# A change to a kernel

A Trainium2 kernel in raw Bass. Each change is traced through the code before it is run; then its result is given, and at the end why.

## The inputs

From the reference program:

~~~python
kernel_name = 'mk_xattn_ffn_d1_seqx_r4_1ac5d1'
~~~

The reference program's inputs, by name, type and shape:

~~~text
x: float32 [8, 256, 512]
ctx_2048: float32 [8, 256, 512]
_lenS2: int32 [8]
L0_xattn_w_q: float32 [512, 512]
L0_xattn_b_q: float32 [512]
L0_xattn_w_k: float32 [512, 512]
L0_xattn_b_k: float32 [512]
L0_xattn_w_v: float32 [512, 512]
L0_xattn_b_v: float32 [512]
L0_xattn_w_k_img: float32 [512, 512]
L0_xattn_b_k_img: float32 [512]
L0_xattn_w_v_img: float32 [512, 512]
L0_xattn_b_v_img: float32 [512]
L0_xattn_w_o: float32 [512, 512]
L0_xattn_b_o: float32 [512]
L0_xattn_g_q: float32 [512]
L0_xattn_g_k: float32 [512]
L0_xattn_g_k_img: float32 [512]
L0_ffn_router_weight: float32 [8, 512]
L0_ffn_router_bias: float32 [8]
L0_ffn_gate_up_proj: float32 [8, 512, 1024]
L0_ffn_gate_up_proj_bias: float32 [8, 1024]
L0_ffn_down_proj: float32 [8, 512, 512]
L0_ffn_down_proj_bias: float32 [8, 512]
~~~

## The kernel

This version passes the check below. Parts that the changes do not touch are left out, as marked.

~~~python
from contextlib import ExitStack
import numpy as np
import concourse.bass as bass
from concourse import mybir
F32 = mybir.dt.float32
F32R = mybir.dt.float32r
BF16 = mybir.dt.bfloat16
U32 = mybir.dt.uint32
I32 = mybir.dt.int32
ALU = mybir.AluOpType
ACT = mybir.ActivationFunctionType
AX = mybir.AxisListType.X
B = 8
S = 256
D = 512
NH = 16
HD = 32
C = 4
NE = 8
T = 2048
LN_EPS = 1e-5
RMS_EPS = 1e-6
SCALE = 1.0 / float(np.sqrt(np.float32(HD)))
ALPHA = 1.702
LIMIT = 7.0
# ... lines 26 to 30 left out
GW = 2048
DW = 2056
def program(nc, x, ctxT, wqkvo, bias, bd3, rwT, wga, wgb, wd, cst, cm, out):
    qs = [nc.dram_tensor(f"qs{b}", (2, HD, NH * S), F32, kind="Internal").ap() for b in range(B)]
    ks = [nc.dram_tensor(f"ks{b}", (2, HD, NH * S), F32, kind="Internal").ap() for b in range(B)]
    vs = [nc.dram_tensor(f"vs{b}", (128, 2 * D), F32, kind="Internal").ap() for b in range(B)]
    hb = nc.dram_tensor("hb", (T, RW), F32, kind="Internal").ap()
    slot = nc.dram_tensor("slot", ((TR + 1) * 128, 1), F32, kind="Internal").ap()
    with ExitStack() as top:
# ... lines 40 to 44 left out
        def op(eng, fn, *waits):
            count[eng] += 1
            queues[eng].append((fn, [w for w in waits if w is not None], done[eng], 1))
            return (done[eng], count[eng])
        def pe(fn, *waits):
            return op("tensor", fn, *waits)
        def dve(fn, *waits):
            return op("vector", fn, *waits)
        def act(fn, *waits):
            return op("scalar", fn, *waits)
        def pool(fn, *waits):
            return op("gpsimd", fn, *waits)
        def dma(eng, key, fn, *waits):
            if key not in dsem:
                dsem[key] = top.enter_context(nc.semaphore(f"d_{key}"))
                dcount[key] = 0
            dcount[key] += 16
            queues[eng].append((fn, [w for w in waits if w is not None], dsem[key], 16))
            return (dsem[key], dcount[key])
        def load(key, dst, src, *waits, eng="sync"):
            return dma(eng, key, lambda e: e.dma_start(dst, src), *waits)
        def sb(ctx, name, shape, dt=F32):
            return ctx.enter_context(nc.sbuf_tensor(name, shape, dt))
        bank = [top.enter_context(nc.psum_tensor(f"bank{i}", [128, 512], F32)) for i in range(8)]
        free = [[] for _ in range(8)]
# ... lines 70 to 75 left out
        half = sb(top, "half", [128, 2])
        run = sb(top, "run", [128, NE])
        rw = sb(top, "rw", [128, C * NE])
        t_id = load("cst", ident[:], cst[0])
        t_cm = load("cm", cmt[:], cm)
        t_tr = load("tri", cstt[:, 0:128], cst[1])
        t_rw = load("rw", rw[:], rwT)
# ... lines 83 to 85 left out
        t_half = dve(lambda e: e.memset(half[:], -0.5))
# ... lines 87 to 96 left out
        SPT = cmt[:, 60:61]
        SPR = cmt[:, 61:62]
        skips = sb(top, "skips", [128, TR + 1])
# ... lines 100 to 105 stand in the diff
                last = None
                for c in range(n):
                    for j, (a, b) in enumerate(((lh[c], rh[c]), (lh[c], rl[c]), (ll[c], rh[c]))):
# ... lines 109 to 111 left out
        def transposes(o, src, n, np_=128, w=128):
            def emit(e):
                for k in range(n):
                    last = nc.tensor.transpose(o[:, k * np_:(k + 1) * np_], src[:, k * w:(k + 1) * w],
# ... lines 116 to 118 left out
        def split_psum(hi, lo, src, ready, *waits):
            th = act(lambda e: e.activation(hi, src, ACT.Copy), ready, *waits)
            tl = dve(lambda e: e.tensor_tensor(lo, src, hi.bitcast(F32), ALU.subtract), th)
            return th, tl
        v_out = [None] * B
        q_out = [None] * B
        k_out = [None] * B
        wo_ctx = ExitStack()
        whi3 = sb(wo_ctx, "wohi", [128, C * D], F32R)
        wlo3 = sb(wo_ctx, "wolo", [128, C * D], F32R)
        bo = sb(wo_ctx, "bo", [128, D])
        bdh = sb(wo_ctx, "bdh", [24, D], F32R)
        bds = sb(wo_ctx, "bds", [24, D], F32R)
        with ExitStack() as ctx:
            WH = [sb(ctx, f"wh{i}", [128, C * D], F32R) for i in range(3)] + [whi3]
            WL = [sb(ctx, f"wl{i}", [128, C * D], F32R) for i in range(3)] + [wlo3]
            wraw = [sb(ctx, f"wraw{i}", [128, C * D]) for i in range(2)]
            bi = [sb(ctx, f"bi{i}", [128, D]) for i in range(5)]
            bdr = sb(ctx, "bdr", [24, D])
            bdl = sb(ctx, "bdl", [24, D])
            xt = [sb(ctx, f"xt{i}", [128, 2, D]) for i in range(2)]
            st6 = sb(ctx, "st6", [128, 2, 6])
            mv = sb(ctx, "mv", [128, 2, 2])
            ve = sb(ctx, "ve", [128, 2])
            rs = sb(ctx, "rs", [128, 2])
            hn = [sb(ctx, f"hn{i}", [128, D]) for i in range(2)]
            hth = [sb(ctx, f"hth{i}", [128, C, S], F32R) for i in range(2)]
            htl = [sb(ctx, f"htl{i}", [128, C, S], F32R) for i in range(2)]
# ... lines 147 to 149 left out
            pf = [sb(ctx, f"pf{i}", [128, D]) for i in range(4)]
            sqj = sb(ctx, "sqj", [128, D])
            ss = [sb(ctx, f"ss{i}", [128, 1]) for i in range(4)]
            sr = [sb(ctx, f"sr{i}", [128, 1]) for i in range(4)]
            qth = [sb(ctx, f"qth{i}", [128, C, S], F32R) for i in range(2)]
            qtl = [sb(ctx, f"qtl{i}", [128, C, S], F32R) for i in range(2)]
            vt = [sb(ctx, f"vt{i}", [128, 2 * D]) for i in range(2)]
# ... lines 157 to 160 left out
            ht_free = [None, None]
            ct_free = [None, None]
            hn_free = [None, None]
            def load_batch(b):
                p = b % 2
                x_in[b] = load(f"x{p}", xt[p][:], x[b * S:(b + 1) * S, :].rearrange("(t p) d -> p t d", p=128), x_free[p])
                c_in[b] = load(f"c{p}", cr[p][:], ctxT[b], *c_free[p])
            load_batch(0)
            b_in = None
            w_t = {}
            def load_w(i, p, *waits):
                return load(f"w{p}", wraw[p][:], wqkvo[i], *waits)
            def split_w(i, p, ready):
                th = act(lambda e: e.activation(WH[i][:], wraw[p][:], ACT.Copy), ready)
                tl = dve(lambda e: e.tensor_tensor(WL[i][:], wraw[p][:], WH[i][:].bitcast(F32), ALU.subtract), th)
                w_t[i] = (th, tl)
                return tl
            w0 = load_w(0, 0)
            w1 = load_w(1, 1)
            for i, dst in enumerate(bi):
                b_in = load("bi", dst[:], bias[i])
            b_in = load("bi", bo[:], bias[5])
            t_bd = load("bd", bdr[:], bd3)
            load_batch(1)
            ht_t = {}
# ... lines 186 to 193 left out
            def layer_norm(b):
                p = b % 2
                for t in range(2):
                    s_ = dve(lambda e, t=t: e.bn_stats(st6[:, t, :], xt[p][:, t, :]), x_in[b], ln_free[0])
# ... lines 198 to 223 stand in the diff
                tl = dve(lambda e: e.tensor_tensor(ctl[p][:], cr[p][:], cth[p][:].bitcast(F32), ALU.subtract), th)
# ... lines 225 to 238 stand in the diff
                tm = dve(lambda e: e.tensor_scalar(bdl[:], bdl[:], ML, None, ALU.mult), tl, t_cm)
                return dve(lambda e: e.scalar_tensor_tensor(out=bds[:], in0=bdh[:].bitcast(F32), scalar=MH, in1=bdl[:],
                                                            op0=ALU.mult, op1=ALU.add), tm)
            pf_free = [None] * 4
            qt_free = [None, None]
            vt_free = [None, None]
            units = 0
            def project(b, kind, t):
                nonlocal units
                p = b % 2
                k = mbank()
                if kind == 0:
                    lh = [hth[p][:, c, t * 128:(t + 1) * 128] for c in range(C)]
                    ll = [htl[p][:, c, t * 128:(t + 1) * 128] for c in range(C)]
                    ready = ht_t[b]
                else:
                    lh = [cth[p][:, c * S + t * 128:c * S + (t + 1) * 128] for c in range(C)]
                    ll = [ctl[p][:, c * S + t * 128:c * S + (t + 1) * 128] for c in range(C)]
                    ready = ct_t[b]
# ... lines 258 to 288 stand in the diff
                    for h4 in range(4):
                        o = dst[n].rearrange("d (h m) -> d h m", h=4)[:, h4, :]
                        i = tile[32 * h4:32 * h4 + 32, :, :].bitcast(F32).rearrange("p c n -> p (c n)")
                        z = load(f"s{kind}", o, i, tok)
# ... lines 293 to 327 stand in the diff
            qst = [sb(ctx, f"qst{i}", [128, NH, S], F32R) for i in range(3)]
            kst = [sb(ctx, f"kst{i}", [128, NH, S], F32R) for i in range(3)]
            vb = [sb(ctx, f"vb{i}", [128, 2 * D]) for i in range(3)]
            mx = [sb(ctx, f"mx{i}", [128, 2, NH]) for i in range(2)]
            nm = [sb(ctx, f"nm{i}", [8, 2, 128]) for i in range(2)]
            pt = [sb(ctx, f"pt{i}", [128, 512]) for i in range(6)]
# ... lines 334 to 349 stand in the diff
            ixf = sb(ctx, "ixf", [128, 2, 8])
            oht = sb(ctx, "oht", [128, 2, 2, NE])
            dd = sb(ctx, "dd", [128, 2])
# ... lines 353 to 364 left out
            ob = [sb(ctx, f"ob{i}", [128, D]) for i in range(2)]
            st_in = {}
            st_free = [over_a, over_a, over_a]
            v_in = {}
            one_t = []
            for i in range(3):
                one_t.append(dve(lambda e, i=i: e.memset(kst[i][96:97, :, :].bitcast(F32), 1.0), *(over_a if i == 0 else ())))
            def load_stacks(b):
                i = b % 3
                w = list(st_free[i])
                for n, (dst, src, tok, part) in enumerate(((qst, qs, q_out, (0, 0, 1)), (kst, ks, k_out, (0, 1, 0)))):
                    for quad, plane in enumerate(part):
                        st_in[b] = load(f"st{i}", dst[i][32 * quad:32 * quad + 32, :, :].bitcast(F32)
                                        .rearrange("p h n -> p (h n)"), src[b][plane], tok[b], *w)
                v_in[b] = load(f"vb{i}", vb[i][:], vs[b], v_out[b], *w)
            mx_t = {}
            nm_t = {}
            m_in = {}
            mx_free = [over_a, over_a]
            def head(b, cb, h4):
                return h4 * 4 + cb
            def score_max(b, n):
                cb, h4 = divmod(n, 4)
                s_ = head(b, cb, h4)
                i = b % 3
                k = n % 2
                def emit(e):
                    for t in range(2):
                        last = nc.tensor.matmul(bank[k][:, t * 256:(t + 1) * 256],
                                                qst[i][0:96, s_, t * 128:(t + 1) * 128], kst[i][0:96, s_, :],
# ... lines 395 to 404 stand in the diff
                    for t in range(2):
                        last = nc.tensor.transpose(bank[k][0:8, t * 128:(t + 1) * 128],
                                                   mx[b % 2][:, t, 8 * half_:8 * half_ + 8], ident[:])
                    return last
                g = pe(emit, mx_t[(b, half_)], *free[k])
                if half_:
                    mx_free[b % 2] = [g]
                a_ = act(lambda e: e.activation(nm[half_][:].rearrange("h t n -> h (t n)"), bank[k][0:8, 0:256],
                                                ACT.Copy, scale=-1.0), g, m_in.get((b - 1, half_)))
                free[k] = [a_]
                row = qst[b % 3][96:97, :, :].bitcast(F32).rearrange("p (h c) n -> p c h n", c=4)
                for j in range(2):
                    m_in[(b, half_)] = load(f"m{half_}", row[:, 2 * half_ + j, :, :],
                                            nm[half_][4 * j:4 * j + 4, :, :].rearrange("h t n -> h (t n)"), a_)
# ... lines 419 to 421 left out
            def probs(b, n):
                cb, h4 = divmod(n, 4)
                s_ = head(b, cb, h4)
# ... lines 425 to 428 left out
                def emit(e):
                    for t in range(2):
                        last = nc.tensor.matmul(bank[k][:, t * 256:(t + 1) * 256],
                                                kst[i][0:97, s_, t * 128:(t + 1) * 128], qst[i][0:97, s_, :],
                                                start=True, stop=True)
                    return last
                g = pe(emit, st_in[b], m_in[(b, n // 8)], one_t[2], *free[k])
                a_ = act(lambda e: e.activation(pt[u][:], bank[k][:], ACT.Exp, scale=SCALE), g, pt_free[u])
                free[k] = [a_]
                pt_t[(b, n)] = (u, a_)
                return g
            o_t = {}
            of_free = [None, None]
            o_free = [None, None]
            gn = [0]
            def values(b, g4):
# ... lines 445 to 447 left out
                us = [pt_t[(b, 4 * g4 + j)] for j in range(4)]
                def emit(e):
                    for half_ in range(2):
                        for t in range(2):
                            for j in range(4):
                                lhs = onef[:] if half_ else vb[b % 3][:, t * D + g4 * 128 + 32 * j:t * D + g4 * 128 + 32 * j + 32]
                                last = nc.tensor.matmul(bank[k][32 * j:32 * j + 32, half_ * 256:half_ * 256 + 256], lhs,
                                                        pt[us[j][0]][:, t * 256:(t + 1) * 256],
                                                        start=(t == 0), stop=(t == 1))
                    return last
# ... lines 458 to 471 stand in the diff
            hr_free = [None, None]
            x2_t = {}
            h2_t = {}
            ob_free = [None, None]
            base_out = []
# ... lines 477 to 506 stand in the diff
                g = pe(transposes(bank[k], hr[t], 4), h2_t[(b, t)], *free[k])
                a_ = act(lambda e: e.activation(h2t[:], bank[k][:], ACT.Copy), g, h2t_free[0])
                free[k] = [a_]
                h2t_t[0] = a_
            h2t_t = [None]
            def router(b, t):
                k = 6
                def emit(e):
                    for c in range(C):
                        last = nc.tensor.matmul(bank[k][:, t * 8:t * 8 + 8], h2t[:, c * 128:(c + 1) * 128],
                                                rw[:, c * NE:(c + 1) * NE], start=(c == 0), stop=(c == C - 1))
                    return last
                g = pe(emit, h2t_t[0], t_rw, *free[k])
                h2t_free[0] = g
                free[k] = [g]
# ... lines 522 to 525 left out
            def choose(b):
                k2 = 6
                c_ = dve(lambda e: e.tensor_tensor(lg[:].rearrange("p t e -> p (t e)"), bank[k2][:, 0:16], RB, ALU.add),
                         lg_t[(b, 0)], lg_t[(b, 1)])
                free[k2] = [c_]
                for t in range(2):
                    m_ = dve(lambda e, t=t: e.max(m8[:, t, :], lg[:, t, :]), c_)
                d_ = dve(lambda e: e.tensor_tensor(dd[:], m8[:, :, 1], m8[:, :, 0], ALU.subtract), m_)
                e_ = act(lambda e: e.activation(ee[:], dd[:], ACT.Exp), d_)
                for t in range(2):
                    i_ = dve(lambda e, t=t: e.max_index(ix[:, t, :], m8[:, t, :], lg[:, t, :]), m_)
                f_ = dve(lambda e: e.tensor_copy(ixf[:], ix[:]), i_)
# ... lines 538 to 543 stand in the diff
                for t in range(2):
                    a_ = dve(lambda e, t=t: e.tensor_scalar(tmp8[:, t, :], oht[:, t, 0, :], wa[:, t:t + 1], None, ALU.mult), w_)
                for t in range(2):
                    y_ = dve(lambda e, t=t: e.scalar_tensor_tensor(out=hr[t][:, 512:520], in0=oht[:, t, 1, :],
                                                                   scalar=wb[:, t:t + 1], in1=tmp8[:, t, :],
                                                                   op0=ALU.mult, op1=ALU.add), a_, w2_, *([hr_free[t]]))
                for t in range(2):
                    z_ = dve(lambda e, t=t: e.tensor_copy(sc3[:, t, 0, :].bitcast(F32R), hr[t][:, 512:520]), y_, s3_free[0])
# ... lines 552 to 561 stand in the diff
                    nc.tensor.matmul(r[:, 0:8], tri[:], M[:, 0, :], start=True, stop=True)
                    nc.tensor.matmul(r[:, 8:16], tri[:], M[:, 1, :], start=True, stop=False)
                    nc.tensor.matmul(r[:, 8:16], ones[:], M[:, 0, :], start=False, stop=True)
                    nc.tensor.matmul(r[:, 16:24], ones[:], M[:, 0, :], start=True, stop=False)
# ... lines 566 to 571 stand in the diff
                run_t[0] = n_
                free[k] = [n_]
                q_ = dve(lambda e: e.tensor_tensor(pr[:], oht[:], pos[:].unsqueeze(2).to_broadcast([128, 2, 2, NE]), ALU.mult), p_)
                r_ = dve(lambda e: e.tensor_reduce(sl[:], pr[:].rearrange("p t j e -> p (t j) e"), AX, ALU.add), q_)
                i_ = dve(lambda e: e.tensor_copy(si[b % 2][:], sl[:]), r_, si_free[b % 2])
                for t in range(2):
                    for j in range(2):
                        n = 2 * t + j
                        z = dma("gpsimd", f"sc{b % 2}", lambda e, n=n, t=t: e.indirect_dma_start(
                            slot, bass.IndirectOffsetOnAxis(ap=si[b % 2][:, n:n + 1], axis=0),
                            TOK[:, 2 * b + t:2 * b + t + 1], None), i_, t_slot)
# ... lines 583 to 589 stand in the diff
                        last = nc.tensor.transpose(bank[k][0:24, t * 128:(t + 1) * 128],
                                                   sc3[:, t, :, :].rearrange("p a e -> p (a e)"), ident[:])
                    return last
                g = pe(emit, z2, *free[k])
# ... lines 594 to 624 stand in the diff
                            gv = values(bD, 3)
                            if bD + 3 < B:
                                st_free[bD % 3] = [gv]
# ... lines 628 to 651 stand in the diff
        with ExitStack() as ctx:
            raw = [sb(ctx, f"raw{i}", [128, DW]) for i in range(3)]
            wh = [sb(ctx, f"eh{i}", [128, 3, GW], F32R) for i in range(2)]
# ... lines 655 to 657 left out
            xh = [sb(ctx, f"xh{i}", [128, C, S], F32R) for i in range(2)]
            xl = [sb(ctx, f"xl{i}", [128, C, S], F32R) for i in range(2)]
            ga = [sb(ctx, f"ga{i}", [128, S]) for i in range(3)]
            up = [sb(ctx, f"up{i}", [128, S]) for i in range(3)]
            sg = [sb(ctx, f"sg{i}", [128, S]) for i in range(3)]
            ah = [sb(ctx, f"ah{i}", [128, C, S], F32R) for i in range(2)]
            al = [sb(ctx, f"al{i}", [128, C, S], F32R) for i in range(2)]
            ys = [sb(ctx, f"ys{i}", [128, D]) for i in range(2)]
# ... lines 666 to 742 left out
            def fetch_w(i, part):
                src = (wga, wgb, wd)[part]
# ... lines 745 to 749 left out
            def split_high(i, part):
                p = i % 2
                th = act(lambda e: e.activation(wh[p][:, part, :], raw[part][:, 0:GW], ACT.Copy), w_in[(i, part)],
                         wh_free[p][part])
                w_hi[(i, part)] = th
            def split_low(i, part):
                p = i % 2
                th = w_hi[(i, part)]
                if part == 1:
                    tb = dve(lambda e: e.tensor_copy(gb[p][:], raw[1][:, GW:DW]), w_in[(i, 1)], *(gb_free[p] or ()))
                tl = dve(lambda e: e.tensor_tensor(wl[p][:, part, :], raw[part][:, 0:GW], wh[p][:, part, :].bitcast(F32),
# ... lines 761 to 770 left out
            def turn_x(i):
                p = i % 2
                for r in range(2):
                    k = 4 + r
                    g = pe(transposes(bank[k], xs[p][:, r, :], 4), xs_in[i], *free[k])
                    th, tl = split_psum(xh[p][:, :, r * 128:(r + 1) * 128], xl[p][:, :, r * 128:(r + 1) * 128],
                                        bank[k][:].rearrange("p (c n) -> p c n", c=4), g, xh_free[p])
                    free[k] = [th, tl]
                a_ = dve(lambda e: e.tensor_tensor(pw[:], xs[p][:, :, 512:520],
# ... lines 780 to 789 left out
            def gate_up(i, m):
# ... lines 791 to 794 left out
                def emit(e):
                    for h in range(2):
                        o = bank[k][:, h * 256:(h + 1) * 256]
                        for c in range(C):
                            off = (c % 2) * 1024 + h * 512 + m * 128
                            lh = wh[p][:, c // 2, off:off + 128]
                            ll = wl[p][:, c // 2, off:off + 128]
# ... lines 802 to 818 left out
            def activate(n):
# ... lines 820 to 828 left out
                z_ = dve(lambda e: e.tensor_tensor(sg[q][:], up[q][:], sg[q][:], ALU.mult), y_, s_)
# ... lines 830 to 902 left out
        def drive(name):
            def body(e):
                seen = {}
                for fn, waits, sem, n in queues[name]:
# ... lines 907 to 910 left out
                    if fn is not None:
                        fn(e).then_inc(sem, n)
# ... lines 913 to 936 left out
def kernel(**inputs):
# ... lines 938 to 965 left out
    args = [nc.dram_tensor(k, v.shape, _mybir.dt.from_np(v.dtype), kind="ExternalInput").ap() for k, v in arrays.items()]
    args.append(nc.dram_tensor("out_0", (T, D), _mybir.dt.float32, kind="ExternalOutput").ap())
# ... lines 968 to 970 left out
~~~

## The check

Each version is built for the chip and then run in the instruction-level simulator with its race detector on. The run must end, and the outputs must be finite and agree with the reference within bounds. A version can fail by a data race, a semaphore race, a deadlock, NaN or inf, wrong values, a read of memory that it has not written, or a refusal by the build. The simulator fills memory that was never written with NaN and refuses most reads of bytes that still belong to an earlier tile.

## Change 1, to the kernel above

~~~diff
--- before.py
+++ after.py
@@ -100,6 +100,14 @@
         t_skip = pool(lambda e: e.memset(skips[:], float(SKIP)))
         t_slot = load("slot", slot.rearrange("(p n) o -> p (n o)", p=128), skips[:], t_skip)
         t_run = dve(lambda e: e.tensor_copy(run[:], EBASE), t_cm)
+        agenda = {}
+        now = [0]
+        def after(n, fn):
+            agenda.setdefault(now[0] + n, []).append(fn)
+        def step_on():
+            now[0] += 1
+            for fn in agenda.pop(now[0], []):
+                fn()
         def mm3(o, lh, ll, rh, rl):
             def emit(e):
                 n = len(lh)
@@ -198,26 +206,36 @@
                 for t in range(2):
                     a_ = dve(lambda e, t=t: e.bn_aggr(mv[:, t, :], st6[:, t, :]), s_)
                 v_ = dve(lambda e: e.tensor_scalar(ve[:], mv[:, :, 1], LN_EPS, None, ALU.add), a_)
-                r_ = pool(lambda e: e.tensor_tensor(rs[:], ve[:], half[:], ALU.pow), v_, t_half)
+                ln_r[0] = pool(lambda e: e.tensor_tensor(rs[:], ve[:], half[:], ALU.pow), v_, t_half)
+            def ln_scale(b):
+                p = b % 2
                 for t in range(2):
                     n_ = dve(lambda e, t=t: e.tensor_scalar(hn[t][:], xt[p][:, t, :], mv[:, t, 0:1], rs[:, t:t + 1],
-                                                            ALU.subtract, ALU.mult), r_, hn_free[t])
+                                                            ALU.subtract, ALU.mult), ln_r[0], hn_free[t])
                     ln_t[(b, t)] = n_
                 ln_free[0] = n_
                 x_free[p] = n_
+            ln_r = [None]
             ln_free = [None]
             ln_t = {}
             def ln_transposes(b):
                 p = b % 2
+                turned = []
                 for t in range(2):
                     k = tbank()
                     g = pe(transposes(bank[k], hn[t], 4), ln_t[(b, t)], t_id, *free[k])
                     hn_free[t] = g
-                    src = bank[k][:].rearrange("p (c n) -> p c n", c=4)
-                    th, tl = split_psum(hth[p][:, :, t * 128:(t + 1) * 128], htl[p][:, :, t * 128:(t + 1) * 128],
-                                        src, g, ht_free[p])
-                    free[k] = [th, tl]
-                ht_t[b] = (th, tl)
+                    turned.append((k, g))
+                def evacuate():
+                    for t, (k, g) in enumerate(turned):
+                        src = bank[k][:].rearrange("p (c n) -> p c n", c=4)
+                        th, tl = split_psum(hth[p][:, :, t * 128:(t + 1) * 128], htl[p][:, :, t * 128:(t + 1) * 128],
+                                            src, g, ht_free[p])
+                        free[k] = [th, tl]
+                    ht_t[b] = (th, tl)
+                for k, g in turned:
+                    free[k] = None
+                return evacuate
             def ctx_split(b):
                 p = b % 2
                 th = act(lambda e: e.activation(cth[p][:], cr[p][:], ACT.Copy), c_in[b], ct_free[p])
@@ -225,14 +243,14 @@
                 ct_t[b] = (th, tl)
                 c_free[p] = [th, tl]
             layer_norm(0)
+            ln_scale(0)
             ctx_split(0)
             r0 = split_w(0, 0, w0)
             w2 = load_w(2, 0, r0)
             r1 = split_w(1, 1, w1)
             w3 = load_w(3, 1, r1)
-            ln_transposes(0)
+            ln_transposes(0)()
             r2 = split_w(2, 0, w2)
-            later = [lambda: split_w(3, 1, w3)]
             def bd_split():
                 th = act(lambda e: e.activation(bdh[:], bdr[:], ACT.Copy), t_bd)
                 tl = dve(lambda e: e.tensor_tensor(bdl[:], bdr[:], bdh[:].bitcast(F32), ALU.subtract), th)
@@ -258,31 +276,47 @@
                 rh = [WH[kind][:, c * D:(c + 1) * D] for c in range(C)]
                 rl = [WL[kind][:, c * D:(c + 1) * D] for c in range(C)]
                 g = pe(mm3(bank[k][:], lh, ll, rh, rl), *ready, *w_t[kind], *free[k])
+                if t == 1 and kind == 0:
+                    ht_free[p] = g
+                if t == 1 and kind == 2:
+                    ct_free[p] = g
                 if kind == 2:
-                    a = dve(lambda e: e.tensor_tensor(vt[p][:, t * D:(t + 1) * D], bank[k][:], bi[2][:], ALU.add),
-                            g, b_in, vt_free[p])
-                    free[k] = [a]
-                    return g, a
+                    def bias_v():
+                        a = dve(lambda e: e.tensor_tensor(vt[p][:, t * D:(t + 1) * D], bank[k][:], bi[2][:], ALU.add),
+                                g, b_in, vt_free[p])
+                        free[k] = [a]
+                        if t == 1:
+                            vt_free[p] = v_out[b] = load(f"v{p}", vs[b], vt[p][:], a)
+                    after(1, bias_v)
+                    return
                 u = units % 4
                 units += 1
-                a = dve(lambda e: e.tensor_tensor(pf[u][:], bank[k][:], bi[kind][:], ALU.add), g, b_in, pf_free[u])
-                free[k] = [a]
-                s_ = act(lambda e: e.activation(sqj[:], pf[u][:], ACT.Square, accum_out=ss[u][:]), a)
-                m_ = dve(lambda e: e.tensor_scalar(ss[u][:], ss[u][:], 1.0 / D, RMS_EPS, ALU.mult, ALU.add), s_)
-                r_ = pool(lambda e: e.tensor_tensor(sr[u][:], ss[u][:], half[:, 0:1], ALU.pow), m_, t_half)
-                return g, (u, r_)
-            def normalise(kind, u, r_):
-                return dve(lambda e: e.scalar_tensor_tensor(out=pf[u][:], in0=pf[u][:], scalar=sr[u][:, 0:1],
-                                                            in1=bi[3 + kind][:], op0=ALU.mult, op1=ALU.mult), r_)
+                def bias():
+                    a = dve(lambda e: e.tensor_tensor(pf[u][:], bank[k][:], bi[kind][:], ALU.add), g, b_in, pf_free[u])
+                    free[k] = [a]
+                    s_ = act(lambda e: e.activation(sqj[:], pf[u][:], ACT.Square, accum_out=ss[u][:]), a)
+                    def root():
+                        m_ = dve(lambda e: e.tensor_scalar(ss[u][:], ss[u][:], 1.0 / D, RMS_EPS, ALU.mult, ALU.add), s_)
+                        r_ = pool(lambda e: e.tensor_tensor(sr[u][:], ss[u][:], half[:, 0:1], ALU.pow), m_, t_half)
+                        after(1, lambda: normalise(b, kind, t, u, r_))
+                    after(1, root)
+                after(1, bias)
+            def normalise(b, kind, t, u, r_):
+                n_ = dve(lambda e: e.scalar_tensor_tensor(out=pf[u][:], in0=pf[u][:], scalar=sr[u][:, 0:1],
+                                                          in1=bi[3 + kind][:], op0=ALU.mult, op1=ALU.mult), r_)
+                after(1, lambda: to_heads(b, kind, t, u, n_))
             def to_heads(b, kind, t, u, n_):
                 k = tbank()
                 g = pe(transposes(bank[k], pf[u], 4), n_, *free[k])
                 pf_free[u] = g
                 src = bank[k][:].rearrange("p (c n) -> p c n", c=4)
-                th, tl = split_psum(qth[kind][:, :, t * 128:(t + 1) * 128], qtl[kind][:, :, t * 128:(t + 1) * 128],
-                                    src, g, qt_free[kind])
-                free[k] = [th, tl]
-                return th, tl
+                def evacuate():
+                    th, tl = split_psum(qth[kind][:, :, t * 128:(t + 1) * 128], qtl[kind][:, :, t * 128:(t + 1) * 128],
+                                        src, g, qt_free[kind])
+                    free[k] = [th, tl]
+                    if t == 1:
+                        store_heads(b, kind, th, tl)
+                after(1, evacuate)
             def store_heads(b, kind, th, tl):
                 dst = (qs if kind == 0 else ks)[b]
                 for n, (tile, tok) in enumerate(((qth[kind], th), (qtl[kind], tl))):
@@ -293,35 +327,24 @@
                 qt_free[kind] = z
                 (q_out if kind == 0 else k_out)[b] = z
             for b in range(B):
-                p = b % 2
-                if 0 < b and b + 1 < B:
-                    load_batch(b + 1)
-                _, q0 = project(b, 0, 0)
-                _, k0 = project(b, 1, 0)
-                nq0 = normalise(0, *q0)
-                if b + 1 < B:
-                    layer_norm(b + 1)
-                _, _ = project(b, 2, 0)
-                nk0 = normalise(1, *k0)
-                to_heads(b, 0, 0, q0[0], nq0)
-                gq, q1 = project(b, 0, 1)
-                ht_free[p] = gq
-                to_heads(b, 1, 0, k0[0], nk0)
-                _, k1 = project(b, 1, 1)
-                nq1 = normalise(0, *q1)
-                if b + 1 < B:
-                    ln_transposes(b + 1)
-                gv, vv = project(b, 2, 1)
-                ct_free[p] = gv
-                vt_free[p] = v_out[b] = load(f"v{p}", vs[b], vt[p][:], vv)
-                nk1 = normalise(1, *k1)
-                store_heads(b, 0, *to_heads(b, 0, 1, q1[0], nq1))
-                if b + 1 < B:
-                    ctx_split(b + 1)
-                store_heads(b, 1, *to_heads(b, 1, 1, k1[0], nk1))
-                if b == 0:
-                    later[0]()
-                    t_bds = bd_split()
+                for n, (kind, t) in enumerate(((0, 0), (1, 0), (2, 0), (0, 1), (1, 1), (2, 1))):
+                    step_on()
+                    project(b, kind, t)
+                    if b + 1 < B:
+                        if n == 0 and b > 0:
+                            load_batch(b + 1)
+                        elif n == 1:
+                            layer_norm(b + 1)
+                        elif n == 2:
+                            ln_scale(b + 1)
+                            ctx_split(b + 1)
+                        elif n == 3:
+                            after(1, ln_transposes(b + 1))
+                    if b == 0 and n == 4:
+                        split_w(3, 1, w3)
+                        t_bds = bd_split()
+            for _ in range(6):
+                step_on()
             over_a = [(done[n], count[n]) for n in ("tensor", "vector", "scalar", "gpsimd")] + \
                      [(dsem[k], dcount[k]) for k in ("s0", "s1", "v0", "v1")]
         with ExitStack() as ctx:
@@ -334,16 +357,16 @@
             rec = [sb(ctx, f"rec{i}", [128, S]) for i in range(1)]
             of = [sb(ctx, f"of{i}", [128, S]) for i in range(2)]
             oh_ = [sb(ctx, f"oh{i}", [128, C, S], F32R) for i in range(2)]
-            ol_ = [sb(ctx, f"ol{i}", [128, C, S], F32R) for i in range(1)]
+            ol_ = [sb(ctx, f"ol{i}", [128, C, S], F32R) for i in range(2)]
             xb = [sb(ctx, f"xb{i}", [128, D]) for i in range(2)]
             hr = [sb(ctx, f"hr{i}", [128, RW]) for i in range(2)]
             h2t = sb(ctx, "h2t", [128, 512])
             st6B = sb(ctx, "st6b", [128, 6])
-            mvB = sb(ctx, "mvb", [128, 2])
-            veB = sb(ctx, "veb", [128, 1])
-            rsB = sb(ctx, "rsb", [128, 1])
-            nmB = sb(ctx, "nmb", [128, 1])
-            nm_free = [None]
+            mvB = [sb(ctx, f"mvb{i}", [128, 2]) for i in range(2)]
+            veB = [sb(ctx, f"veb{i}", [128, 1]) for i in range(2)]
+            rsB = [sb(ctx, f"rsb{i}", [128, 1]) for i in range(2)]
+            nmB = [sb(ctx, f"nmb{i}", [128, 1]) for i in range(2)]
+            nm_free = [None, None]
             lg = sb(ctx, "lg", [128, 2, NE])
             m8 = sb(ctx, "m8", [128, 2, 8])
             ix = sb(ctx, "ix", [128, 2, 8], U32)
@@ -395,10 +418,12 @@
                                                 start=True, stop=True)
                     return last
                 g = pe(emit, st_in[b], *free[k])
-                d_ = dve(lambda e: e.tensor_reduce(mx[b % 2][:, :, n], bank[k][:].rearrange("p (t n) -> p t n", t=2),
-                                                   AX, ALU.max), g, *mx_free[b % 2])
-                free[k] = [d_]
-                mx_t[(b, n // 8)] = d_
+                def reduce():
+                    d_ = dve(lambda e: e.tensor_reduce(mx[b % 2][:, :, n], bank[k][:].rearrange("p (t n) -> p t n", t=2),
+                                                       AX, ALU.max), g, *mx_free[b % 2])
+                    free[k] = [d_]
+                    mx_t[(b, n // 8)] = d_
+                after(1, reduce)
             def send_max(b, half_):
                 k = 7
                 def emit(e):
@@ -458,14 +483,16 @@
                 g = pe(emit, *[u[1] for u in us], v_in[b], t_onef, *free[k])
                 for u in us:
                     pt_free[u[0]] = g
-                r_ = dve(lambda e: e.reciprocal(rec[0][:], bank[k][:, 256:512]), g)
-                m_ = dve(lambda e: e.tensor_tensor(of[f][:], bank[k][:, 0:256], rec[0][:], ALU.mult), r_, of_free[f])
-                free[k] = [m_]
-                h_ = act(lambda e: e.activation(oh_[b % 2][:, g4, :], of[f][:], ACT.Copy), m_, o_free[b % 2])
-                l_ = pool(lambda e: e.tensor_tensor(ol_[0][:, g4, :], of[f][:], oh_[b % 2][:, g4, :].bitcast(F32),
-                                                    ALU.subtract), h_, o_free[(b + 1) % 2])
-                of_free[f] = l_
-                o_t[b] = (h_, l_)
+                def finish():
+                    r_ = dve(lambda e: e.reciprocal(rec[0][:], bank[k][:, 256:512]), g)
+                    m_ = dve(lambda e: e.tensor_tensor(of[f][:], bank[k][:, 0:256], rec[0][:], ALU.mult), r_, of_free[f])
+                    free[k] = [m_]
+                    h_ = act(lambda e: e.activation(oh_[b % 2][:, g4, :], of[f][:], ACT.Copy), m_, o_free[b % 2])
+                    l_ = pool(lambda e: e.tensor_tensor(ol_[b % 2][:, g4, :], of[f][:], oh_[b % 2][:, g4, :].bitcast(F32),
+                                                        ALU.subtract), h_, o_free[b % 2])
+                    of_free[f] = l_
+                    o_t[b] = (h_, l_)
+                after(1, finish)
                 return g
             xb_free = [None, None]
             xb_in = {}
@@ -477,30 +504,35 @@
             lg_t = {}
             def load_x(b):
                 for t in range(2):
-                    xb_in[(b, t)] = load(f"xb{t}", xb[t][:], x[b * S + t * 128:b * S + (t + 1) * 128, :], xb_free[t],
-                                         *(over_a if b == 0 else ()))
+                    z = load(f"xb{t}", xb[t][:], x[b * S + t * 128:b * S + (t + 1) * 128, :], xb_free[t],
+                             *(over_a if b == 0 else ()))
+                    xb_in[(b, t)] = pool(lambda e, t=t: e.tensor_tensor(xb[t][:], xb[t][:], bo[:], ALU.add), z, b_in)
             def out_project(b, t):
                 k = 6 + t
                 lh = [oh_[b % 2][:, c, t * 128:(t + 1) * 128] for c in range(C)]
-                ll = [ol_[0][:, c, t * 128:(t + 1) * 128] for c in range(C)]
+                ll = [ol_[b % 2][:, c, t * 128:(t + 1) * 128] for c in range(C)]
                 rh = [whi3[:, c * D:(c + 1) * D] for c in range(C)]
                 rl = [wlo3[:, c * D:(c + 1) * D] for c in range(C)]
                 g = pe(mm3(bank[k][:], lh, ll, rh, rl), *o_t[b], *w_t[3], *free[k])
                 if t == 1:
                     o_free[b % 2] = g
-                p_ = pool(lambda e: e.tensor_tensor(xb[t][:], xb[t][:], bo[:], ALU.add), xb_in[(b, t)], b_in)
-                a_ = dve(lambda e: e.tensor_tensor(xb[t][:], bank[k][:], xb[t][:], ALU.add), g, p_)
-                free[k] = [a_]
-                s_ = dve(lambda e: e.bn_stats(st6B[:], xb[t][:]), a_)
-                s_ = dve(lambda e: e.bn_aggr(mvB[:], st6B[:]), s_)
-                v_ = dve(lambda e: e.tensor_scalar(veB[:], mvB[:, 1:2], LN_EPS, None, ALU.add), s_)
-                r_ = pool(lambda e: e.tensor_tensor(rsB[:], veB[:], half[:, 0:1], ALU.pow), v_, nm_free[0])
-                n_ = dve(lambda e: e.tensor_scalar(nmB[:], mvB[:, 0:1], rsB[:, 0:1], -1.0, ALU.mult, ALU.mult), r_, nm_free[0])
-                h_ = act(lambda e: e.activation(hr[t][:, 0:512], xb[t][:], ACT.Identity, scale=rsB[:, 0:1],
-                                                bias=nmB[:, 0:1]), n_, hr_free[t])
-                nm_free[0] = h_
-                x2_t[(b, t)] = a_
-                h2_t[(b, t)] = h_
+                free[k] = None
+                def residual():
+                    a_ = dve(lambda e: e.tensor_tensor(xb[t][:], bank[k][:], xb[t][:], ALU.add), g, xb_in[(b, t)])
+                    free[k] = [a_]
+                    s_ = dve(lambda e: e.bn_stats(st6B[:], xb[t][:]), a_)
+                    s_ = dve(lambda e: e.bn_aggr(mvB[t][:], st6B[:]), s_, nm_free[t])
+                    v_ = dve(lambda e: e.tensor_scalar(veB[t][:], mvB[t][:, 1:2], LN_EPS, None, ALU.add), s_)
+                    r_ = pool(lambda e: e.tensor_tensor(rsB[t][:], veB[t][:], half[:, 0:1], ALU.pow), v_, nm_free[t])
+                    def scale():
+                        n_ = dve(lambda e: e.tensor_scalar(nmB[t][:], mvB[t][:, 0:1], rsB[t][:, 0:1], -1.0,
+                                                           ALU.mult, ALU.mult), r_, nm_free[t])
+                        h_ = act(lambda e: e.activation(hr[t][:, 0:512], xb[t][:], ACT.Identity, scale=rsB[t][:, 0:1],
+                                                        bias=nmB[t][:, 0:1]), n_, hr_free[t])
+                        nm_free[t] = h_
+                        h2_t[(b, t)] = h_
+                    after(2, scale)
+                after(1, residual)
             h2t_free = [None]
             def router_turn(b, t):
                 k = 7
@@ -538,6 +570,8 @@
                 o_ = dve(lambda e: e.tensor_tensor(oht[:], IOTA, ixf[:, :, 0:2].unsqueeze(3).to_broadcast([128, 2, 2, NE]),
                                                    ALU.is_equal), f_)
                 M_ = dve(lambda e: e.tensor_tensor(M[:], oht[:, :, 0, :], oht[:, :, 1, :], ALU.add), o_, rk[0])
+                return M_, e_, o_
+            def weigh(b, e_, o_):
                 s_ = dve(lambda e: e.tensor_scalar(se[:], ee[:], 1.0, None, ALU.add), e_)
                 w_ = dve(lambda e: e.reciprocal(wa[:], se[:]), s_)
                 w2_ = dve(lambda e: e.tensor_tensor(wb[:], ee[:], wa[:], ALU.mult), w_)
@@ -552,10 +586,10 @@
                 for t in range(2):
                     z1 = dve(lambda e, t=t: e.tensor_copy(sc3[:, t, 1, :], sc3[:, t, 0, :]), z_)
                     z2 = dve(lambda e, t=t: e.tensor_tensor(sc3[:, t, 2, :], hr[t][:, 512:520], sc3[:, t, 0, :], ALU.subtract), z_)
-                return M_, y_, z2
+                return y_, z2
             s3_free = [None]
             s3t_free = [None]
-            def rank(b, M_, y_, z2):
+            def rank(b, M_):
                 k = 7
                 def emit(e):
                     r = bank[k]
@@ -566,6 +600,10 @@
                     return nc.tensor.matmul(r[:, 16:24], ones[:], M[:, 1, :], start=False, stop=True)
                 g = pe(emit, M_, t_tri, t_ones, *free[k])
                 rk[0] = g
+                free[k] = None
+                return g
+            def place(b, g, y_):
+                k = 7
                 p_ = dve(lambda e: e.tensor_tensor(pos[:], bank[k][:, 0:16].rearrange("p (t e) -> p t e", t=2),
                                                    run[:].unsqueeze(1).to_broadcast([128, 2, NE]), ALU.add), g, t_run, run_t[0])
                 n_ = dve(lambda e: e.tensor_tensor(run[:], bank[k][:, 16:24], run[:], ALU.add), p_)
@@ -583,7 +621,7 @@
                     hr_free[t] = load(f"hr{t}", hb[b * S + t * 128:b * S + (t + 1) * 128, :], hr[t][:], y_)
                 si_free[b % 2] = z
             run_t = [None]
-            def add_bias(b, z2):
+            def turn_scores(b, z2):
                 k = 6
                 def emit(e):
                     for t in range(2):
@@ -594,31 +632,44 @@
                 s3_free[0] = g
                 a_ = act(lambda e: e.activation(s3t[:], bank[k][0:24, 0:256], ACT.Copy), g, s3t_free[0])
                 free[k] = [a_]
+                return a_
+            def add_bias(b, a_):
+                gs = []
                 for t in range(2):
                     k = 7 - t
                     g = pe(lambda e, t=t, k=k: nc.tensor.matmul(bank[k][:], s3t[:, t * 128:(t + 1) * 128], bds[:],
                                                                 start=True, stop=True), a_, t_bds, *free[k])
-                    d_ = dve(lambda e, t=t, k=k: e.tensor_tensor(ob[t][:], bank[k][:], xb[t][:], ALU.add), g, ob_free[t])
-                    free[k] = [d_]
-                    xb_free[t] = d_
-                    ob_free[t] = load(f"ob{t}", out[b * S + t * 128:b * S + (t + 1) * 128, :], ob[t][:], d_)
+                    free[k] = None
+                    gs.append(g)
                 s3t_free[0] = g
-                base_out.append(ob_free[0])
-                base_out.append(ob_free[1])
+                def store():
+                    for t in range(2):
+                        k = 7 - t
+                        d_ = dve(lambda e, t=t, k=k: e.tensor_tensor(ob[t][:], bank[k][:], xb[t][:], ALU.add), gs[t], ob_free[t])
+                        free[k] = [d_]
+                        xb_free[t] = d_
+                        ob_free[t] = load(f"ob{t}", out[b * S + t * 128:b * S + (t + 1) * 128, :], ob[t][:], d_)
+                    base_out.append(ob_free[0])
+                    base_out.append(ob_free[1])
+                    if b + 1 < B:
+                        load_x(b + 1)
+                after(1, store)
             load_stacks(0)
             load_x(0)
             load_stacks(1)
             load_stacks(2)
+            keep = {}
             for step in range(-1, B + 1):
                 bB, bC, bD = step + 1, step, step - 1
                 for n in range(NH):
+                    step_on()
                     if bB < B:
                         score_max(bB, n)
-                        if n == 9:
+                        if n == 10:
                             send_max(bB, 0)
                     if 0 <= bC < B:
                         probs(bC, n)
-                        if n == 1:
+                        if n == 2:
                             send_max(bC, 1)
                     if 0 <= bD:
                         if n == 1:
@@ -628,24 +679,29 @@
                                 load_stacks(bD + 3)
                         elif n == 4:
                             out_project(bD, 0)
-                        elif n == 5:
+                        elif n == 6:
                             out_project(bD, 1)
-                        elif n == 7:
+                        elif n == 8:
                             router_turn(bD, 0)
-                        elif n == 8:
+                        elif n == 9:
                             router(bD, 0)
+                        elif n == 10:
                             router_turn(bD, 1)
-                        elif n == 10:
+                        elif n == 11:
                             router(bD, 1)
-                            M_, y_, z2 = choose(bD)
                         elif n == 12:
-                            rank(bD, M_, y_, z2)
+                            M_, e_, o_ = choose(bD)
+                        elif n == 13:
+                            keep["g"] = rank(bD, M_)
+                            keep["y"], keep["z"] = weigh(bD, e_, o_)
                         elif n == 14:
-                            add_bias(bD, z2)
-                            if bD + 1 < B:
-                                load_x(bD + 1)
+                            place(bD, keep["g"], keep["y"])
+                            keep["a"] = turn_scores(bD, keep["z"])
+                        elif n == 15:
+                            add_bias(bD, keep["a"])
                     if 0 <= bC < B and n >= 5 and n % 4 == 1:
                         values(bC, n // 4 - 1)
+            step_on()
             over_b = [(done[n], count[n]) for n in ("tensor", "vector", "scalar", "gpsimd")] + base_out[-2:] + \
                      [(dsem[k], dcount[k]) for k in ("sc0", "sc1", "hr0", "hr1")]
         wo_ctx.close()
~~~

### Trace

1. The hunks in order.
   - Hunk 1 adds `agenda`, `now`, `after`, `step_on`.
   - Hunk 2 splits `layer_norm` into `layer_norm` and `ln_scale` (`mv`, `rs`, `hn`), and makes `ln_transposes` return `evacuate` (tbank banks, `hth`, `htl`, `free[k] = None`).
   - Hunk 3 fits the prologue to this and drops `later`.
   - Hunk 4 turns `project`, `normalise` and `to_heads` into deferred stages (`pf`, `ss`, `sr`, `vt`, `qth`, `qtl`, `ht_free`, `ct_free`).
   - Hunk 5 is the new batch loop and six drain steps before `over_a`.
   - Hunk 6 doubles `ol_`, `mvB`, `veB`, `rsB`, `nmB`.
   - Hunk 7 defers the `mx` reduction (banks 0, 1).
   - Hunk 8 defers the finish of `values` (`rec`, `of`, `oh_`, `ol_`).
   - Hunk 9 moves the `bo` add into `load_x` and splits `out_project` (banks 6, 7).
   - Hunks 10 to 13 split `choose`/`weigh`, `rank`/`place`, `turn_scores`/`add_bias`/`store`.
   - Hunks 14 and 15 restate the step table and add a last `step_on()`.

2. Can the deferral deadlock? `op` and `dma` return a count only when the instruction is queued, and every wait uses a returned token. Each wait therefore points to an instruction created earlier, and each queue keeps creation order. No cycle can form. What remains is a token read too early (stale, absent or `None`).

3. The agenda. `step_on` increments `now[0]`, pops that list and runs it. A callback calling `after(1, ...)` writes into the list for `now[0]+1`, not the popped one. Closures take `b, kind, t, u, k, g` from their own function's frame, so the outer loop's reuse of `n, t, b` does not reach them.

4. Phase A, unit (b,0,0) at step s: `bias` s+1, `root` s+2, `normalise` s+3, `to_heads` s+4, `evacuate` s+5. Unit (b,0,1) projects at s+3 and evacuates at s+8, where `store_heads` sets `qt_free[0]`. The next batch's (0,0) evacuates at s+11 and reads the new `qt_free[0]`. Kind 1 is shifted by one. `pf[0]` is used again by the unit at s+6, whose `bias` runs at s+7; `pf_free[0]` was set at s+4. `pf[2]`: project s+3, `to_heads` s+7, next bias s+10. `ss[u]` and `sr[u]` are protected through the same chain: the PE transpose waited on `n_`, which waited on `r_`.

5. V path. Project at n=2 gives `bias_v` at n=3; n=5 gives `bias_v` at the next batch's n=0, where `vt_free[p]` and `v_out[b]` are set. `vt[p]` is rewritten two batches later. `mbank` banks: `free[k]` is refreshed by the `step_on` before the next `project`, so even immediate reuse sees it.

6. LayerNorm. `layer_norm(b+1)` at n=1 waits `ln_free[0]`, the last reader of `mv` and `rs`. `ln_scale` at n=2 waits `ln_r[0]` and `hn_free[t]`, set by the previous `ln_transposes`. `ht_free[p]` comes from `project(b,0,1)`, the last reader of `hth[p]`, and the other parity is being written. `ctx_split(b+1)` at n=2 writes parity (b+1)%2 and waits `ct_free` from `project(b-1,2,1)`. `load_batch(b+1)` at n=0 finds `x_free` and `c_free` set during batch b-2.

7. Does `free[k] = None` meet a `*free[k]`? In phase A, `ln_transposes(b+1)` takes two tbank banks at n=3 and its evacuation is last in the list for n=4. `to_heads(b,0,0)` was registered for n=4 earlier (by `normalise` in `step_on` of n=3), so it takes a third bank while the first two are still `None`. With three or more tbank banks it is fine: the calls run n=1, n=2, n=3 twice, n=4, n=5, and each bank is evacuated a step later. With two banks, unpacking `None` would stop the build. The lines of `tbank` are left out, so its width is not shown. It is recorded as the one open dependency.

8. Drain. The last kind-1 unit projects one step before the last, so its evacuation comes four steps after the last loop step; six are given. `over_a` is then taken after all stores, with s0, s1, v0, v1 counted, and no `None` stays.

9. Banks 0 and 1. `score_max(b,n)` at n, `reduce` at n+1, bank reuse at n+2. `send_max(bB,0)` at n=10 needs `mx_t[(b,0)]` from n=7, set finally at n=8. `send_max(bC,1)` at n=2 needs n=15's reduction, set at the next n=0. DVE is strict FIFO, and the waited count is that of the last reduction. `probs(bC,8)` first needs half 1's row, sent at n=2; half 0's row was sent in the previous outer step.

10. Banks 6 and 7 through one outer step:
    - n=0: `store` refills both entries.
    - n=2: `send_max(.,1)` uses 7.
    - n=4: `out_project(.,0)` makes 6 `None`; n=5 `residual` refills it.
    - n=6: 7 `None`; n=7 refilled.
    - n=8, n=10, n=10: 7 by `router_turn`, `send_max`, `router_turn`, each with an ACT token.
    - n=9, n=11: 6 by `router`; n=12: `choose` frees it.
    - n=13: `rank` makes 7 `None`; n=14 `place` refills it, `turn_scores` uses 6.
    - n=15: `add_bias` takes 7 then 6, both `None` until the next n=0.

    No printed use falls in a `None` interval. Readers finish before a new PE write through `free`, so no bank is touched by two engines at once.

11. `scale` runs three steps after its projection: t=0 at n=7 before `router_turn` at 8, t=1 at n=9 before the one at 10. So `h2_t` exists. `mvB[t]` is rewritten after `nm_free[t]` and after `s_`; `veB[t]` follows that; pool's `rsB[t]` waits `v_` and `nm_free[t]`. The shared `st6B` is rewritten only after `a_`, a DVE token later than the former `bn_aggr`.

12. `oh_` and `ol_`. `finish` of group 0 runs at n=6, before `out_project(bD,1)` in that same step's body. Does it read a stale `o_free`? It reads `o_free[bC%2]`; `bD` has the opposite parity, and the needed value came from `out_project(bC-2,1)` one outer step before. The pool write of `ol_[b%2]` waits that same token, matching the doubled buffer. Group 3 finishes at n=2 and `out_project` reads `o_t` at n=4.

13. `xb`. The DMA waits `xb_free[t]`, the `d_` of `store`; the pool add waits `z` and `b_in`; `residual` waits the pool token. The ACT reader `h_` is before the router's PE work and hence before `gs[t]` and `d_`. The next DMA on `xb{t}` therefore cannot mix increments with the earlier wait. Pool touches only SBUF. `load_x(b+1)` runs at n=0, before `residual` at n=5.

14. Routing. `weigh` starts from `e_`; its `w_` is a later DVE count than `o_`, so `oht` is complete for `tmp8`. `M` is guarded by `rk[0]`. `place` waits `g`; its rewrite of `pos` follows the former `q_` through `g`, `M_` and DVE order. The `hr` store waits `y_`, behind `e_`, `lg_t`, `h2t` and `h_`. `sc3` is guarded by `s3_free[0]`, `s3t` by `s3t_free[0]`.

15. Space. `ol_` adds 4,096 bytes. Printed large tiles with the `wo_ctx` ones: phase B has about 183 KB including roughly 4.3 KB for `hr`; phase A has 190,464 bytes and already fits under the same top tiles. The grown phase stays below.

16. Ending. `add_bias(7)` is at n=15 of the last step; the final `step_on()` runs `store` and fills `base_out` before `over_b`. The pool count there covers the reads of `bo`.

17. Weighing: no printed access loses its ordering. The riskiest new access is the `out_project` read of `ol_[b%2]` against deferred pool writes, closed by `o_free[b % 2]` and `*o_t[b]`. The remaining doubt is the hidden width of `tbank` with `None` entries. The forecast is a pass.

Verdict before the run: it passes the check (chance of passing: 90 in 100).

### Result

The version passed the check.

## Why change 1 passed

A near version failed with a data race:

~~~text
RaceCondition: Single-core race (core 0)
WRITE(ol0) without proper synchronization with prior op READ(ol0) which is PE instruction #995, but this WRITE is only synchronized with PE instructions through #988.
Prior Instruction I-1209 :  PE Matmult out=[dt.float32@bank7_set:[[512, 128], [1, 512]]] in=[dt.float32r@wohi_set:[[2048, 128], [1, 512]], dt.float32r@ol0_set+128:[[1024, 128], [1, 128]]] start_tensor_calc=False stop_tensor_calc=False tile_size=(128, 128) tile_position=(0, 0) 
[cut]
~~~

From that version to this one:

~~~diff
--- before.py
+++ after.py
@@ -358,5 +358,5 @@
             of = [sb(ctx, f"of{i}", [128, S]) for i in range(2)]
             oh_ = [sb(ctx, f"oh{i}", [128, C, S], F32R) for i in range(2)]
-            ol_ = [sb(ctx, f"ol{i}", [128, C, S], F32R) for i in range(1)]
+            ol_ = [sb(ctx, f"ol{i}", [128, C, S], F32R) for i in range(2)]
             xb = [sb(ctx, f"xb{i}", [128, D]) for i in range(2)]
             hr = [sb(ctx, f"hr{i}", [128, RW]) for i in range(2)]
@@ -489,6 +489,6 @@
                     free[k] = [m_]
                     h_ = act(lambda e: e.activation(oh_[b % 2][:, g4, :], of[f][:], ACT.Copy), m_, o_free[b % 2])
-                    l_ = pool(lambda e: e.tensor_tensor(ol_[0][:, g4, :], of[f][:], oh_[b % 2][:, g4, :].bitcast(F32),
-                                                        ALU.subtract), h_, o_free[(b + 1) % 2])
+                    l_ = pool(lambda e: e.tensor_tensor(ol_[b % 2][:, g4, :], of[f][:], oh_[b % 2][:, g4, :].bitcast(F32),
+                                                        ALU.subtract), h_, o_free[b % 2])
                     of_free[f] = l_
                     o_t[b] = (h_, l_)
@@ -511,5 +511,5 @@
                 k = 6 + t
                 lh = [oh_[b % 2][:, c, t * 128:(t + 1) * 128] for c in range(C)]
-                ll = [ol_[0][:, c, t * 128:(t + 1) * 128] for c in range(C)]
+                ll = [ol_[b % 2][:, c, t * 128:(t + 1) * 128] for c in range(C)]
                 rh = [whi3[:, c * D:(c + 1) * D] for c in range(C)]
                 rl = [wlo3[:, c * D:(c + 1) * D] for c in range(C)]
~~~

The weak spot is the meeting at n=6. `values(bC, 0)` is called at n=5, and its `finish` runs in the `step_on()` that opens n=6. That is before the same step's body calls `out_project(bD, 1)`, moved there from n=5. When the pool write of `ol_` is created, the token of that last reader does not exist yet.

The near version kept one `ol_` and waited `o_free[(b + 1) % 2]`. That entry still held an older value (`None` at first, later the projection of batch b-3), not b-1. Its message fits: WRITE(ol0) is synchronized with PE only through #988, while READ #995 is a matmul into `bank7` from `ol0_set+128`, which is `out_project(.,1)` with c=0. The message does not print the writer, but the pool subtract in `finish` is the only printed writer of `ol_`.

The passing version writes `ol_[b % 2]`, reads it in `out_project`, and waits `o_free[b % 2]`. That buffer's last reader is `out_project(b-2, 1)`, queued one outer step earlier, so its token exists. The projection of b-1 reads the other buffer. The rule comes from code and message: a reused buffer's write must be ordered after its last reader, here by a wait on that reader's token, and a wait captures whatever token exists when the closure runs. Before the change, `out_project(.,1)` came before `values` inside n=5, so one buffer sufficed.

On a chip. No chip run of this version is shown, and a pass in the simulator leaves that open.

The trace in hindsight. Step 12 decided it: it asked whether group 0's `finish` reads a stale `o_free`, and closed it with parity and the doubled buffer, which is what the near run confirms.

Step 1 is false in one place: "Hunks 10 to 13 split" ... "`turn_scores`/`add_bias`/`store`". The new `add_bias` body and `store` are in hunk 14; hunk 13 only renames the definition.

Step 7 left the width of `tbank` open; the pass settles that no `None` was unpacked. Step 15 rested on left-out lines: 190,464 is reached only by adding the unprinted `cr`, `cth`, `ctl` at two tiles each, and it leaves out small tiles; phase B needs the unprinted `RW`. The pass settles that the space fits.

To carry over. When a buffer's write is deferred by a schedule step or its reader's call is moved, check that the last reader's token is already stored when the deferred closure runs; if not, and no other wait covers that reader, restore the order of the calls or, as here, double the buffer and give it and its token matching parity.
